# A change to a kernel

A Trainium2 kernel in raw Bass for eight cores. Each change is traced through the code before it is run; then its result is given, and at the end why.

## The inputs

From the reference program:

~~~python
kernel_name = 'mk_prb_d1_jaxref_4096_1995b4'
~~~

The reference program's inputs, by name, type and shape, before any split over the cores:

~~~text
L0_attn_x: float32 [1, 8192, 4096]
L0_attn_Wq: float32 [4096, 4096]
L0_attn_bq: float32 [4096]
L0_attn_Wk: float32 [4096, 4096]
L0_attn_bk: float32 [4096]
L0_attn_Wv: float32 [4096, 4096]
L0_attn_bv: float32 [4096]
L0_attn_bias_weight: float32 [16, 3]
L0_ffn_weight: float32 [4096, 4096]
~~~

## The kernel

This version passes the check below. Parts that the changes do not touch are left out, as marked.

~~~python
import contextlib
import math
import numpy as np
import ml_dtypes
import concourse.bass as bass
import concourse.mybir as mybir
F32 = mybir.dt.float32
BF16 = mybir.dt.bfloat16
A = mybir.AluOpType
AX = mybir.AxisListType.X
ACT = mybir.ActivationFunctionType
BF = ml_dtypes.bfloat16
L = 8192
DM = 4096
FS = 512
HD = 256
NM = 16
KCH = 32
NG = 8
NS = 16
MCN = 64
EPS = 1e-5
MAGIC = 12582912.0
KB = 1024
LA = 2
WSLOT = 12
TM = 3
def _build_tables():
# ... lines 29 to 32 left out
    C = np.zeros((n, n, n), dtype=np.float32)
# ... lines 34 to 49 left out
def host_constants():
    C, rev, met = _build_tables()
    biv = C[:, :, [4, 5, 6]]
    scale = 1.0 / math.sqrt(HD)
    bivf = np.ascontiguousarray(biv.transpose(2, 0, 1).reshape(3, 64)).astype(np.float32)
    rconst = np.tile(np.repeat(rev, 8)[None, :], (2, 1)).astype(np.float32)
    dconst = np.tile((scale * np.diag(rev * met)).reshape(1, 64), (2, 1)).astype(np.float32)
    return dict(bivf=bivf, rconst=rconst, dconst=dconst)
def build():
    nc = bass.Bass("TRN2", target_bir_lowering=False)
    d_x = nc.dram_tensor("x", [L, DM], F32, kind="ExternalInput").ap()
    d_xf = nc.dram_tensor("xf", [32, 4, 128, 2048], F32, kind="ExternalInput").ap()
    d_id = nc.dram_tensor("ident", [128, 128], BF16, kind="ExternalInput").ap()
    d_xsl = nc.dram_tensor("xsl", [L, FS], F32, kind="ExternalInput").ap()
    d_wq = nc.dram_tensor("wq", [NG, 128, 4, 512], F32, kind="ExternalInput").ap()
    d_wk = nc.dram_tensor("wk", [NG, 128, 4, FS], F32, kind="ExternalInput").ap()
    d_wv = nc.dram_tensor("wv", [NG, 128, 4, FS], F32, kind="ExternalInput").ap()
    d_wf = nc.dram_tensor("wf", [DM, DM], F32, kind="ExternalInput").ap()
    d_wfs = nc.dram_tensor("wfs", [NG, 128, 4, FS], F32, kind="ExternalInput").ap()
    d_bq = nc.dram_tensor("bq", [128, 4], F32, kind="ExternalInput").ap()
    d_bk = nc.dram_tensor("bk", [128, 4], F32, kind="ExternalInput").ap()
    d_bv = nc.dram_tensor("bv", [1, FS], F32, kind="ExternalInput").ap()
    d_bwT = nc.dram_tensor("bwT", [3, 2], F32, kind="ExternalInput").ap()
    d_bivf = nc.dram_tensor("bivf", [3, 64], F32, kind="ExternalInput").ap()
    d_rc = nc.dram_tensor("rconst", [2, 64], F32, kind="ExternalInput").ap()
    d_dc = nc.dram_tensor("dconst", [2, 64], F32, kind="ExternalInput").ap()
    d_out = nc.dram_tensor("out", [L, FS], F32, kind="ExternalOutput").ap()
    d_kscr = nc.dram_tensor("k_scr", [FS, L], BF16, kind="Internal").ap()
    d_qscr = nc.dram_tensor("q_scr", [FS, L], BF16, kind="Internal").ap()
    d_vscr = nc.dram_tensor("v_scr", [L, FS], BF16, kind="Internal").ap()
    d_rows = nc.dram_tensor("rows_scr", [3, L], F32, kind="Internal").ap()
    d_y0 = nc.dram_tensor("y0_scr", [L, HD], F32, kind="Internal").ap()
    ARENA_PP = 207 * KB + 512
    arena = nc.sbuf_tensor("arena", [128, ARENA_PP], mybir.dt.uint8).__enter__()
    base = nc.lookup_mloc(arena).addr
    def at(name, shape, dtype, off):
        end = off + int(np.prod(shape[1:])) * mybir.dt.size(dtype)
        assert end <= ARENA_PP, (name, end)
        return nc.alloc_sbuf_tensor_at(name, shape, dtype, offset=base + off)
    RA, RB, RC, RD, RE, RF = (0, 32 * KB, 64 * KB + 256, 96 * KB + 256, 128 * KB + 256, 160 * KB + 256)
    RG = RF + 32 * KB
    wkT = at("wkT", [128, KCH, FS], BF16, RA)
    wqT = at("wqT", [128, KCH, FS], BF16, RB)
    wvT = at("wvT", [128, KCH, FS], BF16, RC)
    K_res = at("Kres", [128, 2, L], BF16, RA)
# ... lines 95 to 103 left out
    firstb = [at(f"firstb{i}", [128, 2048], BF16, RC + 8 * KB * i) for i in range(4)]
    stg = at("stg", [128, 2048], BF16, RG)
    bc = at("bc", [128, 2, 512], F32, RG)
    c_id = at("c_id", [128, 128], BF16, RB + 32 * KB)
# ... lines 108 to 115 left out
    def sb(n, s, d):
        off = _pk[0]
        t = at(n, s, d, off)
        _pk[0] = off + ((int(np.prod(s[1:])) * mybir.dt.size(d) + 31) // 32) * 32
        return t
# ... lines 121 to 132 left out
    _pk[0] = RG + 12 * KB
    stat = sb("stat", [128, NM, 4, 4], F32)
    sx_all = sb("sx_all", [128, 64], F32)
    rmul = sb("rmul", [128, 64], F32)
    ones_b = sb("ones_b", [128, 128], BF16)
    c_T = sb("c_T", [128, 256], BF16)
    bkT = sb("bkT", [128, 4], F32)
    bqT = sb("bqT", [128, 4], F32)
    bqTb = sb("bqTb", [128, 4], BF16)
    bqe = sb("bqe", [128, 4], F32)
    c_eps = sb("c_eps", [128, 1], F32)
    nmx = sb("nmx", [128, 4, NM], F32)
    nqk = sb("nqk", [128, 2], F32)
    nsr = sb("nsr", [128, 2], F32)
    eb = sb("eb", [128, 1], F32)
    st_bn = sb("st_bn", [128, 48], F32)
    st_mv = sb("st_mv", [128, 8, 2], F32)
    st_sd = sb("st_sd", [128, 8], F32)
    mx2 = sb("mx2", [128, 2, 4], F32)
    mn2 = sb("mn2", [128, 2, 4], F32)
    prow = sb("prow", [128, 32], F32)
    c_bivf = at("c_bivf", [3, 64], F32, RA + 30 * KB)
    c_rc = at("c_rc", [2, 64], F32, RA + 30 * KB + 256)
    c_dc = at("c_dc", [2, 64], F32, RA + 30 * KB + 512)
    c_bwT = at("c_bwT", [3, 2], F32, RA + 30 * KB + 768)
    c_A = at("c_A", [2, 64], F32, RA + 31 * KB)
    c_Abf = at("c_Abf", [2, 64], BF16, RA + 31 * KB + 256)
    es = contextlib.ExitStack()
    pb = [es.enter_context(nc.psum_tensor(f"pb{i}", [128, 512], F32)) for i in range(8)]
    s_bank = (6, 4, 5)
    f_bank = (6, 7, 2, 3)
    t_bank = ((4, 5, 6), (0, 1), (6,))
    def sem(name):
        return es.enter_context(nc.semaphore(name))
    s_cst, s_abf, s_amm, s_tdma, s_ini = sem("CST"), sem("ABF"), sem("AMM"), sem("TDMA"), sem("INI")
    s_bqm, s_bqe = sem("BQM"), sem("BQE")
    s_ld = [sem(f"LD{i}") for i in range(4)]
    s_vself, s_aself, s_pself = sem("VSELF"), sem("ASELF"), sem("PSELF")
    s_wkc, s_wvc, s_wqc = sem("WKCAST"), sem("WVCAST"), sem("WQCAST")
    s_tf = [sem(f"TMFIRST{i}") for i in range(4)]
    s_wkl = [sem(f"WKLOAD{i}") for i in range(8)]
    s_wql = [sem(f"WQLOAD{i}") for i in range(8)]
    s_wvl = [sem(f"WVLOAD{i}") for i in range(8)]
    s_mv, s_sd = sem("MEANVAR"), sem("STDDEV")
    s_xnt = [sem(f"XNTOK{h}") for h in range(2)]
    s_tg, s_te = sem("TRGROUP"), sem("TREV")
    s_bs, s_rg = sem("BNHALF"), sem("RANGED")
    s_mean, s_rs = sem("MEANS"), sem("RSTDS")
    s_rowm, s_rowr, s_rowf = sem("MEANROW"), sem("RSTDROW"), sem("RMULROW")
    s_bcm, s_bcr, s_bc2 = sem("MEANBC"), sem("RSTDBC"), sem("FFNBC")
    s_xc, s_sc, s_rm = sem("CENTRED"), sem("SCALED"), sem("RMUL")
    s_fold = sem("FOLD")
    s_fev = [sem(f"FOLDEV{i}") for i in range(2)]
    s_pg, s_ev = sem("PROJGROUP"), sem("PROJEV")
    s_ob = [sem(f"OBSTORE{i}") for i in range(4)]
    s_sq, s_nm, s_nr = sem("SQUARE"), sem("NORMMM"), sem("NORMRED")
    s_pr, s_fr = sem("PROJROWS"), sem("FFNROWS")
    s_nq, s_nsq, s_eb = sem("NORMMAX"), sem("NORMSQRT"), sem("EXPBIAS")
    s_kc = [sem(f"KCHUNK{i}") for i in range(8)]
    s_vc = [sem(f"VCHUNK{i}") for i in range(8)]
    s_one = sem("VONES")
    s_q2 = [sem(f"Q2LD{i}") for i in range(2)]
# ... lines 195 to 212 left out
    def units_of(m):
        if m < 4:
            return range(16 + 5 * (m - 2), 21 + 5 * (m - 2))
        return range(26 + 4 * (m - 4), min(30 + 4 * (m - 4), 4 * NM))
    plan = {}
    for m in range(2, NM):
        tm = [("tm", u // 4, 2 * (u % 4) + h) for u in units_of(m) for h in range(2)] if m < NM - 2 else []
        fm = [("fm", m + 1, g) for g in range(8)] if m + 1 < NM else []
        if m == 2:
            order = tm[:8] + fm + tm[8:]
        elif m == 3:
            order = tm[:2] + [t for p in zip(fm, tm[2:6]) for t in p] + fm[4:] + tm[6:]
        else:
            order = [t for p in zip(fm, tm[:4]) for t in p] + fm[len(tm[:4]):] + tm[4:]
        plan[m] = order
        tiles += order
    pos = {t: n for n, t in enumerate(tiles)}
    def ring_free(t):
        if t[0] == "tm":
            u = 4 * t[1] + t[2] // 2
            if t[1] >= TM:
                return (s_rg, ranged(u)) if early_range(t[1], t[2] // 2) else (s_bs, 2 * u + t[2] % 2 + 1)
            return (s_xnt[1], u + 1) if t[2] % 2 else (s_tg, 8 * u + 8)
        if t[0] == "fm":
            return s_xc, 8 * (t[1] - TM) + t[2] + 1
        if t[0] == "wq":
            return s_wqc, t[2] + 1
        return s_wvc, t[2] + 1
    def landed(t):
        if t[0] == "tm" and t[1] == 0 and t[2] >= 4:
            return s_tf[t[2] - 4], 16
        if t[0] in ("wq", "wv"):
            return (s_wql if t[0] == "wq" else s_wvl)[t[2]], 16
        n = pos[t]
        return s_ld[n % 4], 16 * (n // 4 + 1 - (3 if t[1] else 0))
    def tm_tile(m, g):
        if m == 0 and g >= 4:
            return first[g - 4], firstb[g - 4]
        n = pos["tm", m, g]
        return ring[n % 4], ringb[n % 4]
    def wq_tile(g):
        return first[g - 4] if g >= 4 else ring[pos["wq", 0, g] % 4]
    def early_range(m, lc):
        return m >= 6 and lc >= 2
    def ranged(u):
        return sum(early_range(v // 4, v % 4) for v in range(u + 1))
# ... lines 259 to 268 left out
            per += [("wi", 0, g) for g in range(8)]
        if s > WSLOT:
            per += [("xi", 0, g) for g in range(8) if g // 4 == s - WSLOT - 1]
        tiles2.append(per)
    assert nwf == 64 and not late
    last_late = {m: max(g for per in tiles2 for k, m_, g in per if k == "tm" and m_ == m) for m in range(NM)}
    flat2 = [t for per in tiles2 for t in per]
    pos2 = {t: n for n, t in enumerate(flat2)}
    others = [t for t in flat2 if t[0] != "xi"]
    def ring2_free(t):
        if t[0] == "xi":
            return s_xit, 8 * t[1] + t[2] + 1
        return s_t2, others.index(t) + 1
    flat3 = [("xi", lt, g) for lt in range(1, NS) for g in range(8)]
    pos3 = {t: n for n, t in enumerate(flat3)}
    def norm_bank(m, j):
        return 7 if m == 1 else 6 + j % 2
    def tr_bank(m, t):
        if m == 1 and t >= 48:
            return 4 + t % 2
        return t_bank[m][t % len(t_bank[m])]
    def pv_done(i):
        s, mc = divmod(i, MCN)
        return (s_ac, 4 * (s + 1)) if mc >= MCN - 2 else (s_pv, 62 * s + mc + 1)
    def tile_src(t):
        kind, m, g = t
        if kind == "fm":
            return d_xf[2 * m + g % 2, g // 2]
        if kind == "xi":
            return d_xf[2 * m + g // 4, g % 4]
        if kind == "tm":
            r = (4 * m + g // 2) * 128
            return d_x[r:r + 128, (g % 2) * 2048:(g % 2 + 1) * 2048]
        if kind == "wf":
            return d_wf[(g // 2) * 128:(g // 2 + 1) * 128, (g % 2) * 2048:(g % 2 + 1) * 2048]
        return {"wk": d_wk, "wv": d_wv, "wq": d_wq, "wi": d_wfs}[kind][g].rearrange("p a b -> p (a b)")
    def chunks(t, width):
        return t[:].rearrange("p (a b) -> p a b", b=width)
    def load(e, t):
        n = pos[t]
        if n >= 4:
            e.wait_ge(*ring_free(tiles[n - 4]))
        e.dma_start(out=ring[n % 4][:], in_=tile_src(t)).then_inc(landed(t)[0], 16)
    def sync_prog(e):
# ... lines 313 to 324 left out
        def k_chunk(h, c):
            e.dma_start(out=K_res[:, :, c * 1024:(c + 1) * 1024],
                        in_=d_kscr[h * HD:(h + 1) * HD, c * 1024:(c + 1) * 1024].rearrange(
                            "(a p) t -> p a t", p=128)).then_inc(s_kc[c], 16)
        def v_chunk(h, c):
            e.dma_start(out=V_res[:, 8 * c:8 * c + 8, 0:HD],
                        in_=d_vscr[c * 1024:(c + 1) * 1024, h * HD:(h + 1) * HD].rearrange(
                            "(a p) f -> p a f", p=128)).then_inc(s_vc[c], 16)
        def q_load(s):
            h, lt = divmod(s, NS)
            e.dma_start(out=q2[s % 2][:], in_=d_qscr[h * HD:(h + 1) * HD, lt * 512:(lt + 1) * 512].rearrange(
                "(a p) t -> p a t", p=128)).then_inc(s_q2[s % 2], 16)
# ... lines 337 to 377 left out
        def y_load(lt, lc):
            r = lt * 512 + lc * 128
            if lt:
                e.wait_ge(s_out[lc], 16 * lt)
            e.wait_ge(s_yst[lc], 16 * (lt + 1))
            e.dma_start(out=yt[lc][:, 0:HD], in_=d_y0[r:r + 128, :]).then_inc(s_yl[lc], 16)
            e.dma_start(out=yt[lc][:, HD:FS], in_=d_xsl[r:r + 128, HD:FS]).then_inc(s_yl[lc], 16)
        def load3(t):
            n = pos3[t]
            if n >= 2:
                e.wait_ge(*ring2_free(flat3[n - 2]))
            e.dma_start(out=ring[n % 2][:], in_=tile_src(t)).then_inc(s_l3[n % 2], 16)
# ... lines 390 to 401 left out
        for lc in range(4):
            e.wait_ge(s_out[lc], 16 * NS)
    def vector_prog(e):
        nv = [0]
        def then_self(inst):
            nv[0] += 1
            inst.then_inc(s_vself, 1)
        def wait_self():
            e.wait_ge(s_vself, nv[0])
        e.memset(stat[:].rearrange("p a b c -> p (a b c)"), 0.0)
        e.memset(c_eps[:], EPS)
        e.memset(ones_b[:], 1.0)
        e.memset(c_T[:], 0.0).then_inc(s_ini, 1)
        def bilinear():
            e.wait_ge(s_cst, 16 * 7)
            e.wait_ge(s_amm, 1)
            then_self(e.tensor_mul(out=c_A[:], in0=pb[7][0:2, 0:64], in1=c_rc[:]))
            wait_self()
            then_self(e.tensor_add(out=c_A[:], in0=c_A[:], in1=c_dc[:]))
            then_self(e.tensor_copy(out=bqTb[:], in_=bqT[:]))
            wait_self()
            e.tensor_copy(out=c_Abf[:], in_=c_A[:]).then_inc(s_abf, 1)
        def range_half(src, g, last):
            then_self(e.reduce_max(out=mx2[:, g % 2, g // 2:g // 2 + 1], in_=src, axis=AX))
            e.tensor_reduce(out=mn2[:, g % 2, g // 2:g // 2 + 1], in_=src, axis=AX, op=A.min).then_inc(last, 1)
        def moments(m, lc):
            u = 4 * m + lc
            if u:
                e.wait_ge(s_mv, u)
            for h in range(2):
                e.wait_ge(*landed(("tm", m, 2 * lc + h)))
                src = tm_tile(m, 2 * lc + h)[0]
                for i in range(4):
                    j = h * 4 + i
                    inst = e.bn_stats(out=st_bn[:, j * 6:j * 6 + 6], in_=src[:, i * 512:(i + 1) * 512])
                    if i < 3:
                        then_self(inst)
                    else:
                        inst.then_inc(s_bs, 1)
            wait_self()
            e.wait_ge(s_bs, 2 * u + 2)
            if u >= 8:
                e.wait_ge(s_sd, u - 7)
            e.bn_aggr(out=st_mv[:, u % 8, :], in_=st_bn[:]).then_inc(s_mv, 1)
        def means(m, lc):
            u = 4 * m + lc
            e.wait_ge(s_mv, u + 1)
            e.tensor_copy(out=stat[:, m, 1, lc:lc + 1], in_=st_mv[:, u % 8, 0:1]).then_inc(s_mean, 1)
        def rstds(m, lc):
            u = 4 * m + lc
            e.wait_ge(s_sd, u + 1)
            e.reciprocal(out=stat[:, m, 0, lc:lc + 1], in_=st_sd[:, u % 8:u % 8 + 1]).then_inc(s_rs, 1)
        def spread(m, lc):
            if not early_range(m, lc):
                return
            for h in range(2):
                src = tm_tile(m, 2 * lc + h)[0][:]
                then_self(e.reduce_max(out=mx2[:, h, lc:lc + 1], in_=src, axis=AX))
                inst = e.tensor_reduce(out=mn2[:, h, lc:lc + 1], in_=src, axis=AX, op=A.min)
                if h == 0:
                    then_self(inst)
                else:
                    inst.then_inc(s_rg, 1)
            wait_self()
            e.wait_ge(s_rg, ranged(4 * m + lc))
            then_self(e.tensor_max(out=stat[:, m, 2, lc:lc + 1], in0=mx2[:, 0, lc:lc + 1], in1=mx2[:, 1, lc:lc + 1]))
            then_self(e.tensor_tensor(out=stat[:, m, 3, lc:lc + 1], in0=mn2[:, 0, lc:lc + 1],
                                      in1=mn2[:, 1, lc:lc + 1], op=A.min))
        def normed_tokens(m, lc):
            u = 4 * m + lc
            means(m, lc)
            rstds(m, lc)
            e.wait_ge(s_mean, u + 1)
            e.wait_ge(s_rs, u + 1)
            halves = tm_tile(m, 2 * lc), tm_tile(m, 2 * lc + 1)
            for h in range(2):
                if u:
                    e.wait_ge(s_tg, 8 * u - 4 + 4 * h)
                if h:
                    e.wait_ge(s_xnt[0], u + 1)
                e.tensor_scalar(out=halves[0][1][:] if h else stg[:], in0=halves[h][0][:],
                                scalar1=stat[:, m, 1, lc:lc + 1], scalar2=stat[:, m, 0, lc:lc + 1],
                                op0=A.subtract, op1=A.mult).then_inc(s_xnt[h], 1)
        def norm_max(m, j):
            e.wait_ge(s_nm, 4 * m + j + 1)
            e.reduce_max(out=nmx[:, j, m:m + 1], in_=pb[norm_bank(m, j)][:], axis=AX).then_inc(s_nr, 1)
        def centre(m, g):
            t = ring[pos["fm", m, g] % 4]
            p, part = g % 2, g // 2
            e.wait_ge(*landed(("fm", m, g)))
            if g == 0:
                e.wait_ge(s_bcm, 16 * (m - TM + 1))
                e.wait_ge(s_pg, 12 * (m - 1))
            e.tensor_tensor(out=xn[m % 2][:, 8 * part:8 * part + 8, 256 * p:256 * p + 256],
                            in0=chunks(t, 256), in1=bc[:, 1:2, 256 * p:256 * p + 256].broadcast_to([128, 8, 256]),
                            op=A.subtract).then_inc(s_xc, 1)
        def scale(m, r):
            n = 12 * m + r
            if r == 0:
                e.wait_ge(s_bcr, 16 * (m - TM + 1))
            e.wait_ge(s_pg, n + 1)
            e.tensor_tensor(out=pb[n % 6][:], in0=pb[n % 6][:], in1=bc[:, 0, :], op=A.mult).then_inc(s_sc, 1)
        def proj_rows(m):
            e.wait_ge(s_mean, min(4 * (m + 2) + 4, 4 * NM))
            if m > 1:
                e.wait_ge(s_rs, 16 if m == 2 else units_of(m - 1)[-1] + 1)
                e.wait_ge(s_rowr if m > 2 else s_rowm, 64 * (m - 2) if m > 2 else 64)
            wait_self()
            lo = min(m + 1, NM - 2)
            e.transpose(out=prow[:], in_=stat[:, lo:lo + 2, :, :].rearrange("p a b c -> p (a b c)")).then_inc(s_pr, 1)
        def unit_stats(u):
            moments(u // 4, u % 4)
            means(u // 4, u % 4)
            spread(u // 4, u % 4)
        for lc in range(4):
            moments(0, lc)
            normed_tokens(0, lc)
        bilinear()
        def wq_cast(g):
            e.wait_ge(*landed(("wq", 0, g)))
            if g == 0:
                e.wait_ge(s_wkc, 8)
            e.tensor_copy(out=wqb[g][:], in_=chunks(wq_tile(g), 512)).then_inc(s_wqc, 1)
        def fold_evict(k):
            e.wait_ge(s_fold, k + 1)
            e.tensor_copy(out=wqT[:, k, :], in_=pb[f_bank[k % 4]][:]).then_inc(s_fev[1], 1)
        for g in range(2):
            wq_cast(g)
        wq_cast(2)
        for g in range(8):
            if g + 3 < 8:
                wq_cast(g + 3)
            for k in range(4 * g + 1, 4 * g + 4, 2):
                fold_evict(k)
        for j in range(2):
            norm_max(0, j)
        for lc in range(4):
            moments(1, lc)
            normed_tokens(1, lc)
            if lc == 1:
                norm_max(0, 2)
                norm_max(0, 3)
        for lc in range(4):
            moments(2, lc)
            if lc > 1:
                norm_max(1, lc - 2)
            normed_tokens(2, lc)
        norm_max(1, 2)
        for lc in range(4):
# ... lines 551 to 553 left out
        for m in range(2, NM):
            todo = plan[m]
            for r in range(12):
# ... lines 557 to 561 left out
                if m >= TM and r < 8:
                    scale(m, r)
                if r == 1 and m > 2:
                    norm_max(m - 1, 3)
# ... lines 566 to 581 left out
        def normalise(s):
            h, lt = divmod(s, NS)
            for lc in range(4):
                e.wait_ge(s_ae, 4 * s + lc + 1)
                then_self(e.reciprocal(out=rec[:, lc:lc + 1], in_=accs[:, lc, HD:HD + 1]))
            for lc in range(4):
                dst = xs[lc][:] if h == 0 else yt[lc][:, HD:FS]
                if lc == 0:
                    wait_self()
                e.wait_ge(s_xb if h == 0 else s_y, 4 * lt + lc + 1)
                e.scalar_tensor_tensor(out=dst, in0=accs[:, lc, 0:HD], scalar=rec[:, lc:lc + 1], in1=dst,
                                       op0=A.mult, op1=A.add).then_inc(s_nrm, 1)
        def stats2_end(s):
            wait_self()
            mean, rstd = stat[:, s, 1, :], stat[:, s, 0, :]
            hi, lo = stat[:, s, 2, :], stat[:, s, 3, :]
            cols = slice(4 * s, 4 * s + 4)
            late = slice(0, 2) if early_range(s, 3) else slice(0, 4)
# ... lines 600 to 609 left out
            then_self(e.tensor_scalar(out=sx_all[:, cols], in0=tmpa[:], scalar1=1.0 / 127.0, scalar2=1e-8,
                                      op0=A.mult, op1=A.max))
            wait_self()
            then_self(e.reciprocal(out=tmpr[:], in_=sx_all[:, cols]))
            wait_self()
            e.tensor_mul(out=rmul[:, cols], in0=tmpr[:], in1=rstd).then_inc(s_rm, 1)
        def ffn_row_tiles(half):
            e.wait_ge(s_rm, 8 * half + 8)
            mean = nmx[:].rearrange("p a b -> p (a b)")[:, 32 * half:32 * half + 32]
            then_self(e.tensor_copy(out=mean.rearrange("p (a b) -> p a b", b=4),
                                    in_=stat[:, 8 * half:8 * half + 8, 1, :]))
            wait_self()
            e.transpose(out=frow[2 * half][:], in_=mean).then_inc(s_fr, 1)
            e.transpose(out=frow[2 * half + 1][:], in_=rmul[:, 32 * half:32 * half + 32]).then_inc(s_fr, 1)
        def weight_mean():
            e.wait_ge(*ring2_free(("wf", 0, 63)))
            e.reduce_sum(out=wft[:], in_=wfp[:], axis=AX).then_inc(s_wfs, 1)
        def weight_scale():
            e.wait_ge(s_wfm, 1)
            then_self(e.tensor_scalar_mul(out=s_wcol[:], in0=pb[7][:, 0:1], scalar1=1.0 / (DM * DM)))
            wait_self()
            then_self(e.tensor_scalar_add(out=r_wcol[:], in0=s_wcol[:], scalar1=1e-8))
            wait_self()
            then_self(e.reciprocal(out=r_wcol[:], in_=r_wcol[:]))
            wait_self()
        def wi_group(t, g):
            then_self(e.tensor_scalar(out=t, in0=t, scalar1=r_wcol[:], scalar2=1.0,
                                      op0=A.mult, op1=A.min))
            wait_self()
            then_self(e.tensor_scalar(out=t, in0=t, scalar1=-1.0, scalar2=MAGIC, op0=A.max, op1=A.add))
            wait_self()
            e.tensor_scalar(out=wiT[:, 4 * g:4 * g + 4, :], in0=t, scalar1=MAGIC, scalar2=None,
                            op0=A.subtract).then_inc(s_t2, 1)
        def xi_tile(t, lt, g):
# ... lines 644 to 648 left out
            wait_self()
            then_self(e.tensor_tensor(out=x_, in0=x_, in1=bc[:, 1:2, cols].broadcast_to([128, 8, 256]), op=A.mult))
            wait_self()
            if lt == 1 and g == 0:
# ... lines 653 to 658 left out
        for s in range(NS):
            if s == WSLOT:
                weight_scale()
            for k, t in enumerate(tiles2[s]):
                n = pos2[t]
                src = ring[n % 3][:]
                e.wait_ge(s_l2[n % 3], 16 * (n // 3 + 1))
                if t[0] == "tm":
                    range_half(src, t[2], s_t2)
                elif t[0] == "wf":
                    e.tensor_reduce(out=wfp[:, t[2]:t[2] + 1], in_=src, axis=AX, op=A.add,
                                    apply_absolute_value=True).then_inc(s_t2, 1)
                elif t[0] == "wi":
# ... lines 672 to 686 left out
        def xi_next(lt, g):
            n = pos3["xi", lt, g]
            e.wait_ge(s_l3[n % 2], 16 * (n // 2 + 1))
            xi_tile(ring[n % 2], lt, g)
        def ffn_out(lt, lc):
            n = 4 * lt + lc
            e.wait_ge(s_ff, n + 1)
            e.wait_ge(s_yb, n + 1)
            e.scalar_tensor_tensor(out=yt[lc][:], in0=pb[7][:], scalar=sx_all[:, n:n + 1], in1=yt[lc][:],
                                   op0=A.mult, op1=A.add).then_inc(s_y, 1)
        for lt in range(NS):
            normalise(NS + lt - 1)
# ... lines 699 to 704 left out
    def scalar_prog(e):
        def std(m, lc):
            u = 4 * m + lc
            e.wait_ge(s_mv, u + 1)
            if u >= 8:
                e.wait_ge(s_rs, u - 7)
            e.activation(out=st_sd[:, u % 8:u % 8 + 1], in_=st_mv[:, u % 8, 1:2], func=ACT.Sqrt, bias=c_eps[:]).then_inc(s_sd, 1)
        def evict(m, r):
            n = 12 * m + r
            sl = n % 4
            if m >= TM and r < 8:
                e.wait_ge(s_sc, 8 * (m - TM) + r + 1)
            else:
                e.wait_ge(s_pg, n + 1)
            if m >= TM and r == 8:
                e.wait_ge(s_rs, 4 * m + 4)
            if n >= 4:
                e.wait_ge(s_ob[sl], 16 * (n // 4))
            src = pb[n % 6][:]
            if r < 8:
                b = (bkT if r < 4 else bqe)[:, r % 4:r % 4 + 1]
                e.activation(out=ob[sl][:], in_=src, func=ACT.Identity, bias=b).then_inc(s_ev, 1)
                k = 8 * m + r
                if k >= 4:
                    e.wait_ge(s_nm, k // 2 - 1)
                e.activation(out=sq[r % 4][:], in_=src, func=ACT.Square, bias=b).then_inc(s_sq, 1)
            elif m < TM:
                e.copy(out=ob[sl][:], in_=src).then_inc(s_ev, 1)
            else:
                e.activation(out=ob[sl][:], in_=src, func=ACT.Copy,
                             scale=stat[:, m, 0, r - 8:r - 7]).then_inc(s_ev, 1)
            e.wait_ge(s_ev, n + 1)
            if r < 8:
                scr = d_kscr if r < 4 else d_qscr
                dst = scr[(r % 4) * 128:(r % 4 + 1) * 128, m * 512:(m + 1) * 512]
            else:
                dst = d_vscr[m * 512 + (r - 8) * 128:m * 512 + (r - 7) * 128, :]
            e.dma_start(out=dst, in_=ob[sl][:]).then_inc(s_ob[sl], 16)
        def wk_cast(g):
            e.wait_ge(s_wkl[g], 16)
            if g == 7:
                e.wait_ge(s_tdma, 16 * 32)
            e.copy(out=wkT[:, 4 * g:4 * g + 4, :], in_=chunks(wkl[g], 512)).then_inc(s_wkc, 1)
        def tr_evict(m, lc):
            for q in range(8):
                t = 8 * (4 * m + lc) + q
                e.wait_ge(s_tg, t + 1)
                e.copy(out=xn[m % 2][:, 4 * q:4 * q + 4, lc * 128:(lc + 1) * 128],
                       in_=pb[tr_bank(m, t)][:].rearrange("p (a b) -> p a b", b=128)).then_inc(s_te, 1)
        for lc in range(4):
            std(0, lc)
            tr_evict(0, lc)
        for g in range(8):
            wk_cast(g)
        for r in range(4):
            evict(0, r)
        e.wait_ge(s_bqm, 1)
        e.copy(out=bqe[:], in_=pb[7][:, 0:4]).then_inc(s_bqe, 1)
        def wv_cast(g):
            e.wait_ge(*landed(("wv", 0, g)))
            if g == 0:
                e.wait_ge(s_wqc, 8)
            e.copy(out=wvT[:, 4 * g:4 * g + 4, :], in_=chunks(ring[pos["wv", 0, g] % 4], 512)).then_inc(s_wvc, 1)
        for k in range(0, 32, 2):
            e.wait_ge(s_fold, k + 1)
            e.copy(out=wqT[:, k, :], in_=pb[f_bank[k % 4]][:]).then_inc(s_fev[0], 1)
            if k >= 18 and k % 4 == 2:
                wv_cast((k - 18) // 4)
        e.wait_ge(s_bqe, 1)
        for r in range(4, 8):
            evict(0, r)
            wv_cast(r)
        for lc in range(2):
            std(1, lc)
            tr_evict(1, lc)
        for r in range(8, 12):
            evict(0, r)
        for lc in range(2, 4):
            std(1, lc)
            tr_evict(1, lc)
        std(2, 0)
        std(2, 1)
        for r in range(4):
            evict(1, r)
        for lc in range(4):
# ... lines 790 to 794 left out
        for m in range(2, NM):
            prior = range(4 * TM, 4 * TM + 4) if m == 2 else list(units_of(m - 1))[2:] if m < NM - 1 else ()
            now = list(units_of(m))[:2] if m < NM - 2 else ()
            for r in range(12):
                if r == 11 and m == NM - 1:
                    e.wait_ge(s_nq, 1)
                    e.activation(out=nsr[:], in_=nqk[:], func=ACT.Sqrt).then_inc(s_nsq, 1)
                evict(m, r)
                for u in prior if r == 3 else now[:1] if r == 5 else now[1:] if r == 8 else ():
                    std(u // 4, u % 4)
        e.wait_ge(s_eb, 1)
        def acc_evict(s):
            for lc in range(4):
                e.wait_ge(s_ac, 4 * s + lc + 1)
                if s:
                    e.wait_ge(s_nrm, 4 * (s - 1) + lc + 1)
                else:
                    e.wait_ge(s_ob[lc], 16 * 48)
                e.copy(out=accs[:, lc, :], in_=pb[lc][:, 0:HD + 1]).then_inc(s_ae, 1)
        for i in range(2 * NS * MCN):
            s, mc = divmod(i, MCN)
            e.wait_ge(s_sr, i + 1)
            if i >= 4:
                e.wait_ge(*pv_done(i - 4))
            e.activation(out=expS[i % 4][:], in_=pb[s_bank[i % 3]][:], func=ACT.Exp, bias=eb[:]).then_inc(s_ex, 1)
            if mc == 0 and s:
                acc_evict(s - 1)
        acc_evict(2 * NS - 1)
    def tensor_prog(e):
        e.wait_ge(s_cst, 16 * 7)
        e.matmul(pb[7][0:2, 0:64], c_bwT[:], c_bivf[:], start=True, stop=True).then_inc(s_amm, 1)
        def bias_mm():
            e.wait_ge(s_tdma, 16 * 32)
            e.wait_ge(s_abf, 1)
            for j in range(4):
                inst = e.matmul(pb[7][:, j:j + 1], c_T[:, (j // 2) * 128:(j // 2 + 1) * 128], bqTb[:, j:j + 1],
                                start=True, stop=True)
            inst.then_inc(s_bqm, 1)
        def bank_free(n):
            if n >= 6:
                e.wait_ge(s_ev, n - 5)
                k = n - 6
                m, r = divmod(k, 12)
                if r < 8:
                    e.wait_ge(s_sq, 8 * m + r + 1)
        def proj_group(m, r, w, k):
            n = 12 * m + r
            c = r % 4
            cols = slice(c * 128, (c + 1) * 128)
            x_ = xn[m % 2]
            if r < 8:
                lhs, rhs = w[:, k, cols], x_[:, k, :]
            else:
                lhs, rhs = x_[:, k, cols], w[:, k, :]
            return e.matmul(pb[n % 6][:], lhs, rhs, start=(k == 0), stop=(k == KCH - 1))
        def streamed(m, r0, w, ready):
            for r in range(r0, r0 + 4):
                bank_free(12 * m + r)
            for g in range(8):
                ready(g)
                for k in range(4 * g, 4 * g + 4):
                    for r in range(r0, r0 + 4):
                        inst = proj_group(m, r, w, k)
                        if k == KCH - 1:
                            inst.then_inc(s_pg, 1)
        def transpose_group(m, t):
            u, q = divmod(t, 8)
            h = q // 4
            if q % 4 == 0:
                e.wait_ge(s_xnt[h], u + 1)
            prior = t - len(t_bank[m])
            if prior >= 0:
                e.wait_ge(s_te, prior + 1)
            if t == 32:
                e.wait_ge(s_ev, 8)
                e.wait_ge(s_sq, 8)
            if t in (48, 49):
                e.wait_ge(s_ev, 11 + t - 48)
            if t == 64:
                e.wait_ge(s_nr, 4)
            src = tm_tile(m, 2 * (u % 4))[1] if h else stg
            for j in range(4):
                f = 4 * (q % 4) + j
                inst = e.matmul(pb[tr_bank(m, t)][:, j * 128:(j + 1) * 128], src[:, f * 128:(f + 1) * 128], c_id[:],
                                start=(j == 0), stop=(j == 3))
            inst.then_inc(s_tg, 1)
        def transpose_unit(m, lc):
            for q in range(8):
                transpose_group(m, 8 * (4 * m + lc) + q)
        def by_group(m, r, w):
            bank_free(12 * m + r)
            for k in range(KCH):
                if m == 1 and r % 2 == 0 and k % 4 == 0:
                    transpose_group(2, 8 * (8 + r // 2 - 2) + k // 4)
                if m >= TM and r == 0 and k % 8 == 0:
                    e.wait_ge(s_xc, 8 * (m - TM) + 2 * (k // 8) + 2)
                inst = proj_group(m, r, w, k)
            inst.then_inc(s_pg, 1)
        def norm_mm(m, j):
            q = 4 * m + j
            e.wait_ge(s_sq, 2 * q + 2)
            if q >= 2:
                e.wait_ge(s_nr, q - 1)
            if m == 1:
                e.wait_ge(s_nr, q)
            if q == 8:
                e.wait_ge(s_te, 96)
            for i in range(2):
                inst = e.matmul(pb[norm_bank(m, j)][:], ones_b[:], sq[(2 * j + i) % 4][:], start=(i == 0),
                                stop=(i == 1))
            inst.then_inc(s_nm, 1)
        def fold(g):
            e.wait_ge(s_wqc, g + 1)
            for kk in range(4):
                k = 4 * g + kk
                if k >= 4:
                    e.wait_ge(s_fev[k % 2], (k - 4) // 2 + 1)
                if k == 1:
                    e.wait_ge(s_bqe, 1)
                if k == 2:
                    e.wait_ge(s_ev, 3)
                    e.wait_ge(s_sq, 3)
                if k == 3:
                    e.wait_ge(s_ev, 4)
                    e.wait_ge(s_sq, 4)
                for oc in range(4):
                    inst = e.matmul(pb[f_bank[k % 4]][:, oc * 128:(oc + 1) * 128],
                                    wqb[g][:, oc, kk * 128:(kk + 1) * 128],
                                    c_T[:, (oc // 2) * 128:(oc // 2 + 1) * 128],
                                    start=(oc == 0), stop=(oc == 3))
                inst.then_inc(s_fold, 1)
        def tokens_ready(m):
            e.wait_ge(s_te, 32 * (m + 1))
        def k_halves(m):
            for r in range(4):
                bank_free(12 * m + r)
            for hf in range(2):
                for lc in range(2 * hf, 4 * hf):
                    transpose_unit(m, lc)
                e.wait_ge(s_te, 32 * m + 16 * hf + 16)
                cols = slice(hf * 256, (hf + 1) * 256)
                for r in range(4):
                    for k in range(KCH):
                        inst = e.matmul(pb[(12 * m + r) % 6][:, cols], wkT[:, k, r * 128:(r + 1) * 128],
                                        xn[m % 2][:, k, cols], start=(hf == 0 and k == 0),
                                        stop=(hf == 1 and k == KCH - 1))
                    if hf == 1:
                        inst.then_inc(s_pg, 1)
        def k_ready0(g):
            e.wait_ge(s_wkc, g + 1)
        def q_ready0(g):
            if g + 2 < 8:
                fold(g + 2)
            for i in range(2):
                e.wait_ge(s_fev[i], 2 * (g + 1))
        def v_ready0(g):
            e.wait_ge(s_wvc, g + 1)
            if g in (4, 6):
                norm_mm(0, g // 2)
            if g in (5, 7):
                transpose_unit(1, g // 2 - 2)
        for m in range(NM):
            if m == 0:
                for lc in range(4):
                    transpose_unit(0, lc)
                tokens_ready(0)
                streamed(0, 0, wkT, k_ready0)
                bias_mm()
                fold(0)
                fold(1)
                streamed(0, 4, wqT, q_ready0)
                norm_mm(0, 0)
                norm_mm(0, 1)
                streamed(0, 8, wvT, v_ready0)
            else:
                if m == 1:
                    k_halves(1)
                elif m == 2:
                    tokens_ready(2)
                for r in range(4 if m == 1 else 0, 12):
                    by_group(m, r, (wkT, wqT, wvT)[r // 4])
                    if r in (4, 6, 8, 10):
                        norm_mm(m, r // 2 - 2)
        def qk(i):
            s, mc = divmod(i, MCN)
            if mc == 0:
                e.wait_ge(s_q2[s % 2], 16 * (s // 2 + 1))
# ... lines 982 to 985 left out
            if i == 1:
                e.wait_ge(s_ev, 12 * NM)
            if i >= 3:
                e.wait_ge(s_ex, i - 2)
            for d in range(2):
                inst = e.matmul(pb[s_bank[i % 3]][:], K_res[:, d, mc * 128:(mc + 1) * 128], q2[s % 2][:, d, :],
                                start=(d == 0), stop=(d == 1))
            inst.then_inc(s_sr, 1)
        def pv_wait(i):
            s, mc = divmod(i, MCN)
            e.wait_ge(s_ex, i + 1)
            if i == 0:
                e.wait_ge(s_one, 1)
            if s in (0, NS) and mc % 8 == 0:
                e.wait_ge(s_vc[mc // 8], 16 * (s // NS + 1))
        def pv_one(i, lc):
            mc = i % MCN
            return e.matmul(pb[lc][:, 0:HD + 1], expS[i % 4][:, lc * 128:(lc + 1) * 128], V_res[:, mc, 0:HD + 1],
                            start=(mc == 0), stop=(mc == MCN - 1))
        def pv(i):
            s, mc = divmod(i, MCN)
            pv_wait(i)
            for lc in range(4):
                if mc == 0 and s:
                    e.wait_ge(s_ae, 4 * (s - 1) + lc + 1)
                inst = pv_one(i, lc)
            inst.then_inc(s_pv, 1)
        def pv_last(i):
            pv_wait(i)
            pv_wait(i + 1)
            for lc in range(4):
                pv_one(i, lc)
                pv_one(i + 1, lc).then_inc(s_ac, 1)
        def ffn(lt, lc):
            n = 4 * lt + lc
            if n == 0:
                e.wait_ge(*ring2_free(("wi", 0, 7)))
            e.wait_ge(s_xit, 8 * lt + 4 * (lc // 2) + 4)
            if n:
                e.wait_ge(s_y, n)
            for k in range(KCH):
                inst = e.matmul(pb[7][:], xi[lt % 2][:, k, lc * 128:(lc + 1) * 128], wiT[:, k, :],
                                start=(k == 0), stop=(k == KCH - 1))
            inst.then_inc(s_ff, 1)
        NI = 2 * NS * MCN
        for i in range(LA):
            qk(i)
        for i in range(NI):
            s, mc = divmod(i, MCN)
            if i == WSLOT * MCN:
                e.wait_ge(s_wfs, 1)
                e.matmul(pb[7][:, 0:1], ones_f[:], wft[:], start=True, stop=True).then_inc(s_wfm, 1)
            if s >= NS and mc % 16 == 0:
                ffn(s - NS, mc // 16)
            if i + LA < NI:
                qk(i + LA)
            if mc < MCN - 2:
                pv(i)
            elif mc == MCN - 1:
                pv_last(i - 1)
    def gpsimd_prog(e):
        for dst, src in ((c_bwT, d_bwT), (c_bivf, d_bivf), (c_rc, d_rc), (c_dc, d_dc), (bkT, d_bk), (bqT, d_bq),
                         (c_id, d_id)):
            e.dma_start(out=dst[:], in_=src).then_inc(s_cst, 16)
        e.wait_ge(*landed(("tm", 0, 5)))
        for g in range(8):
            e.dma_start(out=wkl[g][:], in_=tile_src(("wk", 0, g))).then_inc(s_wkl[g], 16)
        for g in range(4):
            load(e, ("wq", 0, g))
        for g in range(4, 8):
            e.wait_ge(*((s_xnt[1], g // 2 + 1) if g % 2 else (s_tg, 8 * (g // 2) + 8)))
            e.dma_start(out=first[g - 4][:], in_=tile_src(("wq", 0, g))).then_inc(s_wql[g], 16)
        for g in range(8):
            load(e, ("wv", 0, g))
        def row_store(k, m, col, done):
            for b in range(4):
                e.dma_start(out=d_rows[k, m * 512:(m + 1) * 512].rearrange("(c b i) -> b c i", b=4, i=32)[b],
                            in_=prow[32 * b + col:32 * b + col + 4, :]).then_inc(done, 16)
        def row_load(k, m, done, landed_at, there):
            e.wait_ge(done, landed_at)
            e.dma_start(out=bc[:, k, :], in_=d_rows[k, m * 512:(m + 1) * 512].rearrange(
                "(a b) -> a b", a=1).partition_broadcast(128)).then_inc(there, 16)
        e.wait_ge(s_pr, 1)
        row_store(1, TM, 20, s_rowm)
        e.wait_ge(s_tg, 32 * TM)
        row_load(1, TM, s_rowm, 64, s_bcm)
        for m in range(2, NM - 1):
            e.wait_ge(s_pr, m)
# ... lines 1074 to 1087 left out
        def y0_store(s):
            for lc in range(4):
                r = s * 512 + lc * 128
                e.wait_ge(s_nrm, 4 * s + lc + 1)
                e.dma_start(out=d_y0[r:r + 128, :], in_=xs[lc][:]).then_inc(s_yst[lc], 16)
        def ffn_row_store(half):
            e.wait_ge(s_fr, 2 * half + 2)
            for k in range(2):
                for b in range(4):
                    e.dma_start(out=d_rows[1 + k, 4096 * half:4096 * half + 4096].rearrange(
                        "(x b i) -> b x i", b=4, i=32)[b],
                                in_=frow[2 * half + k][32 * b:32 * b + 32, :]).then_inc(s_rowf, 16)
        def ffn_rows(lt):
            e.wait_ge(s_rowf, 128 * (lt // 8 + 1))
            if lt:
                e.wait_ge(s_xit, 8 * lt)
            e.dma_start(out=bc[:], in_=d_rows[1:3, lt * 512:(lt + 1) * 512].partition_broadcast(128)
                        ).then_inc(s_bc2, 16)
# ... lines 1106 to 1114 left out
        def out_store(lt, lc):
            n = 4 * lt + lc
            r = lt * 512 + lc * 128
            e.wait_ge(s_nrm, 64 + n + 1)
            e.dma_start(out=d_out[r:r + 128, :], in_=yt[lc][:]).then_inc(s_out[lc], 16)
        def y_bias(lt, lc):
            e.wait_ge(s_yl[lc], 32 * (lt + 1))
            e.tensor_tensor(out=yt[lc][:, HD:FS], in0=yt[lc][:, HD:FS], in1=bv_bc[:, HD:FS],
                            op=A.add).then_inc(s_yb, 1)
# ... lines 1124 to 1133 left out
        for lc in range(4):
# ... lines 1135 to 1153 left out
    def by_feature(w):
        return np.ascontiguousarray(w.T.reshape(NG, 4, 128, FS).transpose(0, 2, 1, 3))
# ... lines 1156 to 1178 left out
def assemble(results):
    return np.concatenate([np.asarray(r["out"]) for r in results],
                          axis=1).reshape(1, L, DM)
from concourse.bass_utils import run_bass_kernel_spmd
_NC_CACHE = {}
def kernel(**inputs):
    maps = make_in_maps(inputs, ncore=8)
    if "nc" not in _NC_CACHE:
        _NC_CACHE["nc"] = build()
    nc = _NC_CACHE["nc"]
    res = run_bass_kernel_spmd(nc, maps, core_ids=list(range(8)))
    return assemble(res.results)
~~~

## The check

Each version is built for the chip and then run in the instruction-level simulator with its race detector on. The run must end, and the outputs must be finite and agree with the reference within bounds. A version can fail by a data race, a semaphore race, a deadlock, NaN or inf, wrong values, a read of memory that it has not written, or a refusal by the build. The simulator fills memory that was never written with NaN and refuses most reads of bytes that still belong to an earlier tile.

## Change 1, to the kernel above

~~~diff
--- before.py
+++ after.py
@@ -151,6 +151,7 @@
     mx2 = sb("mx2", [128, 2, 4], F32)
     mn2 = sb("mn2", [128, 2, 4], F32)
     prow = sb("prow", [128, 32], F32)
+    nmr = sb("nmr", [128, 4], F32)
     c_bivf = at("c_bivf", [3, 64], F32, RA + 30 * KB)
     c_rc = at("c_rc", [2, 64], F32, RA + 30 * KB + 256)
     c_dc = at("c_dc", [2, 64], F32, RA + 30 * KB + 512)
@@ -174,6 +175,7 @@
     s_wql = [sem(f"WQLOAD{i}") for i in range(8)]
     s_wvl = [sem(f"WVLOAD{i}") for i in range(8)]
     s_mv, s_sd = sem("MEANVAR"), sem("STDDEV")
+    s_nmr = sem("MEANOVERSTD")
     s_xnt = [sem(f"XNTOK{h}") for h in range(2)]
     s_tg, s_te = sem("TRGROUP"), sem("TREV")
     s_bs, s_rg = sem("BNHALF"), sem("RANGED")
@@ -283,6 +285,8 @@
     pos3 = {t: n for n, t in enumerate(flat3)}
     def norm_bank(m, j):
         return 7 if m == 1 else 6 + j % 2
+    def fold_bank(k):
+        return f_bank[k % 2 if k < 8 else k % 4]
     def tr_bank(m, t):
         if m == 1 and t >= 48:
             return 4 + t % 2
@@ -474,7 +478,10 @@
             e.wait_ge(s_mean, u + 1)
             e.wait_ge(s_rs, u + 1)
             halves = tm_tile(m, 2 * lc), tm_tile(m, 2 * lc + 1)
-            for h in range(2):
+            if m == 0:
+                e.scalar_tensor_tensor(out=nmr[:, lc:lc + 1], in0=stat[:, m, 1, lc:lc + 1], scalar=-1.0,
+                                       in1=stat[:, m, 0, lc:lc + 1], op0=A.mult, op1=A.mult).then_inc(s_nmr, 1)
+            for h in range(1 if m == 0 else 2):
                 if u:
                     e.wait_ge(s_tg, 8 * u - 4 + 4 * h)
                 if h:
@@ -516,19 +523,27 @@
         for lc in range(4):
             moments(0, lc)
             normed_tokens(0, lc)
-        bilinear()
+            if lc == 0:
+                bilinear()
         def wq_cast(g):
             e.wait_ge(*landed(("wq", 0, g)))
-            if g == 0:
-                e.wait_ge(s_wkc, 8)
+            e.wait_ge(s_wkc, g // 2 + 1)
             e.tensor_copy(out=wqb[g][:], in_=chunks(wq_tile(g), 512)).then_inc(s_wqc, 1)
         def fold_evict(k):
             e.wait_ge(s_fold, k + 1)
-            e.tensor_copy(out=wqT[:, k, :], in_=pb[f_bank[k % 4]][:]).then_inc(s_fev[1], 1)
-        for g in range(2):
-            wq_cast(g)
+            e.tensor_copy(out=wqT[:, k, :], in_=pb[fold_bank(k)][:]).then_inc(s_fev[1], 1)
+        wq_cast(0)
+        wq_cast(1)
+        e.wait_ge(s_wkc, 5)
+        fold_evict(1)
+        fold_evict(3)
         wq_cast(2)
-        for g in range(8):
+        fold_evict(5)
+        fold_evict(7)
+        e.wait_ge(s_wkc, 8)
+        wq_cast(3)
+        wq_cast(4)
+        for g in range(2, 8):
             if g + 3 < 8:
                 wq_cast(g + 3)
             for k in range(4 * g + 1, 4 * g + 4, 2):
@@ -745,29 +760,43 @@
             if g == 7:
                 e.wait_ge(s_tdma, 16 * 32)
             e.copy(out=wkT[:, 4 * g:4 * g + 4, :], in_=chunks(wkl[g], 512)).then_inc(s_wkc, 1)
+        def fold_evict(k):
+            e.wait_ge(s_fold, k + 1)
+            e.copy(out=wqT[:, k, :], in_=pb[fold_bank(k)][:]).then_inc(s_fev[0], 1)
         def tr_evict(m, lc):
             for q in range(8):
                 t = 8 * (4 * m + lc) + q
                 e.wait_ge(s_tg, t + 1)
                 e.copy(out=xn[m % 2][:, 4 * q:4 * q + 4, lc * 128:(lc + 1) * 128],
                        in_=pb[tr_bank(m, t)][:].rearrange("p (a b) -> p a b", b=128)).then_inc(s_te, 1)
+        def second_half(lc):
+            e.wait_ge(s_nmr, lc + 1)
+            src, dst = tm_tile(0, 2 * lc + 1)
+            e.activation(out=dst[:], in_=src[:], func=ACT.Identity, bias=nmr[:, lc:lc + 1],
+                         scale=stat[:, 0, 0, lc:lc + 1]).then_inc(s_xnt[1], 1)
         for lc in range(4):
             std(0, lc)
+            second_half(lc)
             tr_evict(0, lc)
-        for g in range(8):
+        for g in range(4):
             wk_cast(g)
+        e.wait_ge(s_bqm, 1)
+        e.copy(out=bqe[:], in_=pb[7][:, 0:4]).then_inc(s_bqe, 1)
+        for g in range(4, 8):
+            wk_cast(g)
+            if g >= 6:
+                fold_evict(2 * g - 12)
+        fold_evict(4)
+        fold_evict(6)
         for r in range(4):
             evict(0, r)
-        e.wait_ge(s_bqm, 1)
-        e.copy(out=bqe[:], in_=pb[7][:, 0:4]).then_inc(s_bqe, 1)
         def wv_cast(g):
             e.wait_ge(*landed(("wv", 0, g)))
             if g == 0:
                 e.wait_ge(s_wqc, 8)
             e.copy(out=wvT[:, 4 * g:4 * g + 4, :], in_=chunks(ring[pos["wv", 0, g] % 4], 512)).then_inc(s_wvc, 1)
-        for k in range(0, 32, 2):
-            e.wait_ge(s_fold, k + 1)
-            e.copy(out=wqT[:, k, :], in_=pb[f_bank[k % 4]][:]).then_inc(s_fev[0], 1)
+        for k in range(8, 32, 2):
+            fold_evict(k)
             if k >= 18 and k % 4 == 2:
                 wv_cast((k - 18) // 4)
         e.wait_ge(s_bqe, 1)
@@ -903,22 +932,22 @@
                 inst = e.matmul(pb[norm_bank(m, j)][:], ones_b[:], sq[(2 * j + i) % 4][:], start=(i == 0),
                                 stop=(i == 1))
             inst.then_inc(s_nm, 1)
-        def fold(g):
-            e.wait_ge(s_wqc, g + 1)
-            for kk in range(4):
-                k = 4 * g + kk
-                if k >= 4:
-                    e.wait_ge(s_fev[k % 2], (k - 4) // 2 + 1)
+        def fold(ks):
+            for k in ks:
+                g, kk = divmod(k, 4)
+                e.wait_ge(s_wqc, g + 1)
+                prior = k - 2 if k < 10 else 0 if k < 12 else k - 4
+                if prior > 0 or k == 2:
+                    e.wait_ge(s_fev[k % 2], prior // 2 + 1)
+                if k == 0:
+                    e.wait_ge(s_te, 32)
                 if k == 1:
                     e.wait_ge(s_bqe, 1)
-                if k == 2:
-                    e.wait_ge(s_ev, 3)
-                    e.wait_ge(s_sq, 3)
-                if k == 3:
-                    e.wait_ge(s_ev, 4)
-                    e.wait_ge(s_sq, 4)
+                if k in (10, 11):
+                    e.wait_ge(s_ev, k - 7)
+                    e.wait_ge(s_sq, k - 7)
                 for oc in range(4):
-                    inst = e.matmul(pb[f_bank[k % 4]][:, oc * 128:(oc + 1) * 128],
+                    inst = e.matmul(pb[fold_bank(k)][:, oc * 128:(oc + 1) * 128],
                                     wqb[g][:, oc, kk * 128:(kk + 1) * 128],
                                     c_T[:, (oc // 2) * 128:(oc // 2 + 1) * 128],
                                     start=(oc == 0), stop=(oc == 3))
@@ -941,10 +970,14 @@
                     if hf == 1:
                         inst.then_inc(s_pg, 1)
         def k_ready0(g):
+            if g == 3:
+                bias_mm()
+            if g >= 5:
+                fold(range(2 * g - 10, 2 * g - 8))
             e.wait_ge(s_wkc, g + 1)
         def q_ready0(g):
-            if g + 2 < 8:
-                fold(g + 2)
+            if 0 < g < 7:
+                fold(range(4 * g + 4, 4 * g + 8))
             for i in range(2):
                 e.wait_ge(s_fev[i], 2 * (g + 1))
         def v_ready0(g):
@@ -959,9 +992,7 @@
                     transpose_unit(0, lc)
                 tokens_ready(0)
                 streamed(0, 0, wkT, k_ready0)
-                bias_mm()
-                fold(0)
-                fold(1)
+                fold(range(6, 8))
                 streamed(0, 4, wqT, q_ready0)
                 norm_mm(0, 0)
                 norm_mm(0, 1)
~~~

### Trace

1. The hunks in order.
   - New tile `nmr` [128, 4] F32 after `prow`.
   - New semaphore `s_nmr`.
   - New `fold_bank(k)`: banks 6/7 for k < 8, `f_bank[k % 4]` after.
   - `normed_tokens`: for m = 0 adds a write of `nmr`, and only h = 0 stays on Vector.
   - Vector start: `bilinear()` moves after lc = 0; `wq_cast` waits `g // 2 + 1` on `s_wkc`; fold evictions are reordered.
   - Scalar: new `fold_evict` and `second_half`; the `bqe` copy moves after `wk_cast(3)`; evictions of k = 0..6 go before `evict(0, 0)`.
   - Tensor: `fold(ks)` with new waits; `k_ready0` issues `bias_mm` and folds 0..5; `q_ready0` issues folds 8..31; folds 6 and 7 follow the K stream.

2. Space. `nmr` adds 16 bytes per partition, rounded to 32, after `prow` in the packed area. The `at` assertion guards the end. Growth is negligible.

3. `nmr` value and order. `scalar_tensor_tensor` gives (mean * -1.0) * rstd. Vector has waited `s_mean >= u + 1` and `s_rs >= u + 1` just before, so both inputs have landed. Each lc owns its own column, so nothing is overwritten. Scalar waits `s_nmr >= lc + 1`, then computes x * rstd + nmr, which is (x - mean) * rstd. The ACTIVATE form func(scale * in + bias) with [P, 1] operands is what the Trainium skill's ScalarE page states. Arithmetic and operands hold.

4. Fold banks and their previous users.
   - k = 0 uses bank 6, last used by the m = 0 transposes; `s_te >= 32` covers it.
   - k = 1 uses bank 7 after `s_bqe >= 1`.
   - k = 2 and 3 wait for one eviction on `s_fev[0]` and `s_fev[1]`.
   - k = 8 has prior 6 and waits `s_fev[0] >= 4`; bank 6 was last used by k = 6.
   - k = 10 and 11 use banks 2 and 3, with `s_ev` and `s_sq` at 3 and 4, the K groups r = 2 and 3.
   - k = 12 has prior 8, the bank-6 user; k = 31 has prior 27, the bank-3 user.

   K holds banks 0..3 while folds 0..7 use only 6 and 7. Q uses 4, 5, 0, 1 while later folds use 2, 3, 6, 7. Every bank has its predecessor awaited.

5. Does the new interleaving close a cycle? Tensor at g = 3 issues `bias_mm`, needing `s_abf` and `s_tdma`; the bilinear now runs earlier on Vector, needing only `s_cst` and `s_amm`. The TDMA issue is in lines left out. Scalar casts 0..3, waits `s_bqm`, copies `bqe`, casts 4..6, then waits `s_fold >= 1`. Tensor issues folds 0 and 1 at g = 5 after `s_wkc >= 5`. At g = 6 fold 2 needs `s_fev[0] >= 1`, which Scalar gives right after cast 6. At g = 7 fold 4 needs `s_fev[0] >= 2`, given after cast 7. Folds 6 and 7 need counts of 3, from k = 4 and k = 5, whose evictions precede. Vector casts wq 0, 1, then 2, matching `s_wqc` demands of 1, 2 and 3 at folds 0, 4 and 8. Folds 28..31 fall at `q_ready0(6)`, and g = 7 asks for 16 of each. No cycle shows.

6. `wqb` and `wqT` against `wkl`. The addresses of `wqb` and `wkl` are in lines left out. The weaker wait `g // 2 + 1` fits two 4 KiB `wqb` tiles per 8 KiB `wkl` tile, and `s_wkc >= 5` before k = 1..7 fits 8 KiB of `wqT` over one `wkl` tile. Scalar's eviction of k = 0 follows `s_fold >= 1`, which Tensor issues only after `s_wkc >= 5`. Nothing printed contradicts the layout.

7. Where does `second_half` put its result, and where does Tensor look for it? The writer: `src, dst = tm_tile(0, 2 * lc + 1)` and `e.activation(out=dst[:], ...)`. So `dst` is the BF16 view belonging to the odd tile. The old code wrote `out=halves[0][1][:] if h else stg[:]`, with `halves[0] = tm_tile(m, 2 * lc)`, the even tile's view. The reader, untouched by any hunk, is `src = tm_tile(m, 2 * (u % 4))[1] if h else stg`, the even tile's view.

8. Numbers for step 7. For lc = 0 the write goes to `ringb[pos["tm", 0, 1] % 4]` and the read is from `ringb[pos["tm", 0, 0] % 4]`. For lc = 2 `tm_tile(0, 5)` yields `firstb[1]` at RC + 8 KiB, while Tensor reads `tm_tile(0, 4)[1]`, `firstb[0]` at RC. For lc = 3 it writes `firstb[3]` and reads `firstb[2]`. The `firstb` addresses are printed and each tile spans 4 KiB, so the two do not overlap. The normalised second half of every token unit of m = 0 is never read.

9. What do the read bytes hold? The F32 partners `first` and `ring` are in omitted lines, but the spacing of 8 KiB for 4 KiB tiles, and the old even write that waits `s_xnt[0]` for the reader of the even F32 tile, point to a BF16 view over its own F32 tile. Then Tensor reads raw F32 x as BF16: every other element is the low 16 mantissa bits of a float. For ordinary float32 data these are close to uniform, so about 1 in 256 has exponent field 255, which is inf or NaN. One unit reads 128 × 2048 elements, half of them low halves, so hundreds are non-finite. If the view were over separate memory, it would be unwritten and NaN-filled as well.

10. Does it spread? The transposes multiply by `c_id`; a NaN, or inf times 0, makes NaN across output elements. `tr_evict` copies these to `xn[0]`, feeding K, Q and V of m = 0, then the norms.

11. Is the misplaced read also unordered? Tensor waits `s_xnt[1] >= u + 1`, which follows `s_nmr`, which follows Vector's waits on both halves' loads. The overwrite of an even slot waits `s_tg` at 8u + 8, and of an odd slot waits `s_xnt[1]`, after Scalar's read and write. So the bad read is ordered, and no race precedes it.

12. Weighing. Banks, fold counts and waits hold on the printed lines; the omitted layout is a lesser risk. The certain fault, on every schedule, is the odd-tile destination against the even-tile read. It should surface as NaN from reinterpreted float bits; finite wrong values would need x with special low bits. A report of unwritten memory is possible only under the unlikely separate layout.

Verdict before the run: it produces NaN or inf (chance of passing: 3 in 100).

### Result

The version read memory that it had not written, or went out of bounds.

~~~text
RuntimeError: Attempt to read data for sbuf tensor ringb0_73 (id: 37) accessed memory that's potentially conflicting with
  - ring0_69 (line 88, 
~~~

## Trying a fix

Step 7 of the trace found this fault. In the cut message, `ringb0_73` is the even-tile view Tensor reads and `ring0_69` the aliased F32 tile. The repair needs that view as destination, plus `s_xnt[0] >= lc + 1`, since Vector's first half still reads the even F32 tile.

~~~diff
--- before.py
+++ after.py
@@ -772,5 +772,6 @@
         def second_half(lc):
             e.wait_ge(s_nmr, lc + 1)
-            src, dst = tm_tile(0, 2 * lc + 1)
+            e.wait_ge(s_xnt[0], lc + 1)
+            src, dst = tm_tile(0, 2 * lc + 1)[0], tm_tile(0, 2 * lc)[1]
             e.activation(out=dst[:], in_=src[:], func=ACT.Identity, bias=nmr[:, lc:lc + 1],
                          scale=stat[:, 0, 0, lc:lc + 1]).then_inc(s_xnt[1], 1)
~~~

Scalar now writes the view that `transpose_group` reads, after Vector has finished with the even F32 tile. The new wait closes no cycle: Vector's first half of unit u needs only `s_tg >= 8 * u - 4`, and Scalar has already evicted unit u - 1. Each m = 0 unit has its own even tile. The remaining risk is the earlier weight casts and folds over left-out addresses, which the first fault could have hidden. Chance of passing: 86 in 100.

The patched version passed the check.

The pass confirms that the new destination and its `s_xnt[0]` wait cure the fault; the patched version was not run on a chip. Neither line was tested alone. The patch gives up the overlap of Scalar's second half with Vector's first half of the same unit. The forecast's "needs only `s_tg >= 8 * u - 4`" is false: `normed_tokens` also waits on `s_mean` and `s_rs`, the latter behind Scalar's earlier `std(0, lc)`, so still no cycle.

## Why change 1 failed

The deciding rule is that each BF16 view must be written before it is read; it comes from the message and the stated check. Before the change, Vector wrote `halves[0][1][:] if h else stg[:]`, the view Tensor reads, after `e.wait_ge(s_xnt[0], u + 1)`. By the code, a chip would be harmed too: Tensor would multiply raw F32 bits read as BF16 (not run).

The trace in hindsight. The verdict before the run named the right cause but the wrong symptom: it expected NaN, and the simulator refused the read. Steps 7 and 8 decided it, pairing `dst` with the unchanged `src`.

Step 12 is false twice. "It should surface as NaN from reinterpreted float bits": the read itself was refused. "A report of unwritten memory is possible only under the unlikely separate layout": the report came with the shared layout. The stated check already refused bytes belonging to an earlier tile.

The result settles step 9's guess of overlap for that ring pair and leaves the NaN spread of step 10 not run. The failing run did not reach far enough to test step 6's `wqb`/`wkl` layout or step 5's omitted TDMA lines; the patched version passed the check with both in place.

To carry over. When a change moves a producer to another engine and picks its destination anew, match that destination's index with every unchanged reader, with the waits that free both slots, and with a wait for the last reader of the bytes it overwrites. Where separate tiles share bytes, as `ring0` and `ringb0` do, expect this simulator to refuse most reads of the stale view before any NaN spreads.
